# Moving per-token head norms onto matmuls and the second layer norm's normalisation onto ScalarE in the software-pipelined attention loop

A Trainium2 kernel in raw Bass, reviewed for correctness before it was run.

## The reference

~~~python
import numpy as np
import jax
import jax.numpy as jnp
def _softmax(x, axis=-1):
    return jax.nn.softmax(x, axis=axis)
def _gelu(x):
    return jax.nn.gelu(x, approximate=True)
def _silu(x):
    return jax.nn.silu(x)
def _sigmoid(x):
    return jax.nn.sigmoid(x)
def _layernorm(x, axis=-1, eps=1e-05):
    m = jnp.mean(x, axis=axis, keepdims=True)
    v = jnp.var(x, axis=axis, keepdims=True)
    return (x - m) / jnp.sqrt(v + eps)
def _scatter_add(tgt, idx, src, axis=0):
    return tgt.at[idx].add(src)
def _segment_sum(src, seg, n):
    return jax.ops.segment_sum(src, seg, n)
kernel_name = 'mk_adaln_d1_jaxref_r8_2fb08e'
def setup_inputs(seed: int=0):
    np.random.seed(seed)
    _w = jnp.asarray
    def _L0_attn_setup():
        import jax, jax.numpy as jnp
        import numpy as np
        B, T = (2, 256)
        DENSE = 128
        SPARSE = 128
        NH = 8
        HD = SPARSE // NH
        WINDOW = 64
        K = 32
        RANK = HD // 4
        GATE_THRESH = 0.2
        def _causal_window_indices(t_len, window):
            pos = jnp.arange(t_len)
            off = jnp.arange(window)
            idx = jnp.clip(pos[:, None] - off[None, :], 0, t_len - 1)
            mask = idx <= pos[:, None]
            return (idx, mask)
        def _dynamic_metric(field, w1, b1, w2, b2, base):
            sig = field.mean(axis=1)
            if field.shape[1] >= 8:
                sig = sig + field[:, ::8].mean(axis=1) * 0.5
            h = jax.nn.gelu(sig @ w1 + b1, approximate=False)
            mod = (h @ w2 + b2).reshape(field.shape[0], NH, HD)
            return jax.nn.softplus(base[None] + 0.1 * mod)
        key = jax.random.key(seed)
        ks = jax.random.split(key, 12)
        return {'x': jax.random.normal(ks[0], (B, T, DENSE), dtype=jnp.float32), 'enc_q': jax.random.normal(ks[1], (NH, DENSE, HD), dtype=jnp.float32) * 0.02, 'enc_v': jax.random.normal(ks[2], (NH, DENSE, HD), dtype=jnp.float32) * 0.02, 'metric_w1': jax.random.normal(ks[3], (SPARSE, SPARSE // 2), dtype=jnp.float32) * (1.0 / np.sqrt(SPARSE)), 'metric_b1': jnp.zeros((SPARSE // 2,), dtype=jnp.float32), 'metric_w2': jax.random.normal(ks[4], (SPARSE // 2, NH * HD), dtype=jnp.float32) * (1.0 / np.sqrt(SPARSE // 2)), 'metric_b2': jnp.zeros((NH * HD,), dtype=jnp.float32), 'base_metric': jnp.ones((NH, HD), dtype=jnp.float32) * 0.1, 'hebb_U': jax.random.normal(ks[5], (NH, HD, RANK), dtype=jnp.float32) * 0.01, 'hebb_V': jax.random.normal(ks[6], (NH, RANK, HD), dtype=jnp.float32) * 0.01, 'decoder': jax.random.normal(ks[7], (NH * HD, DENSE), dtype=jnp.float32) * 0.02}
    _L0_attn_in = _L0_attn_setup()
    def _L0_ffn_setup():
        import jax, jax.numpy as jnp
        import numpy as np
        B, L, H = (8, 256, 128)
        E, K, R = (8, 2, 64)
        def _gates(cls_tok, Wr):
            logits = cls_tok @ Wr.T
            top_vals, top_idx = jax.lax.top_k(logits, K)
            neg_inf = jnp.full_like(logits, -jnp.inf)
            rows = jnp.arange(logits.shape[0])[:, None]
            masked = neg_inf.at[rows, top_idx].set(top_vals)
            return jax.nn.softmax(masked, axis=-1)
        key = jax.random.key(seed)
        k1, k2, k3, k4 = jax.random.split(key, 4)
        x = jax.random.normal(k1, (B, L, H), dtype=jnp.float32)
        Wr = jax.random.normal(k2, (E, H), dtype=jnp.float32) * (1.0 / np.sqrt(H))
        A = jax.random.normal(k3, (E, R, H), dtype=jnp.float32) * (1.0 / np.sqrt(H))
        Bw = jax.random.normal(k4, (E, H, R), dtype=jnp.float32) * (1.0 / np.sqrt(R))
        return {'x': x, 'Wr': Wr, 'A': A, 'Bw': Bw}
    _L0_ffn_in = _L0_ffn_setup()
    _L0_c = _w((lambda *s: np.random.randn(*s).astype(np.float32) * 0.05)(8, 128))
    _L0_wmod = _w((lambda *s: np.random.randn(*s).astype(np.float32) * 0.05)(128, 6 * 128) * 128 ** (-0.5))
    _d = {'L0_attn_x': _L0_attn_in['x'], 'L0_attn_enc_q': _L0_attn_in['enc_q'], 'L0_attn_enc_v': _L0_attn_in['enc_v'], 'L0_attn_metric_w1': _L0_attn_in['metric_w1'], 'L0_attn_metric_b1': _L0_attn_in['metric_b1'], 'L0_attn_metric_w2': _L0_attn_in['metric_w2'], 'L0_attn_metric_b2': _L0_attn_in['metric_b2'], 'L0_attn_base_metric': _L0_attn_in['base_metric'], 'L0_attn_hebb_U': _L0_attn_in['hebb_U'], 'L0_attn_hebb_V': _L0_attn_in['hebb_V'], 'L0_attn_decoder': _L0_attn_in['decoder'], 'L0_ffn_Wr': _L0_ffn_in['Wr'], 'L0_ffn_A': _L0_ffn_in['A'], 'L0_ffn_Bw': _L0_ffn_in['Bw'], 'L0_c': _L0_c, 'L0_wmod': _L0_wmod}
    _x0 = _d['L0_attn_x']
    _d['L0_attn_x'] = jax.random.normal(jax.random.fold_in(jax.random.key(seed), 1), (8, 1024, 128), dtype=_x0.dtype)
    del _x0
    return _d
def reference(L0_attn_x, L0_attn_enc_q, L0_attn_enc_v, L0_attn_metric_w1, L0_attn_metric_b1, L0_attn_metric_w2, L0_attn_metric_b2, L0_attn_base_metric, L0_attn_hebb_U, L0_attn_hebb_V, L0_attn_decoder, L0_ffn_Wr, L0_ffn_A, L0_ffn_Bw, L0_c, L0_wmod):
    def _L0_attn_ref(x, enc_q, enc_v, metric_w1, metric_b1, metric_w2, metric_b2, base_metric, hebb_U, hebb_V, decoder):
        import jax, jax.numpy as jnp
        import numpy as np
        B, T = (2, 256)
        DENSE = 128
        SPARSE = 128
        NH = 8
        HD = SPARSE // NH
        WINDOW = 64
        K = 32
        RANK = HD // 4
        GATE_THRESH = 0.2
        def _causal_window_indices(t_len, window):
            pos = jnp.arange(t_len)
            off = jnp.arange(window)
            idx = jnp.clip(pos[:, None] - off[None, :], 0, t_len - 1)
            mask = idx <= pos[:, None]
            return (idx, mask)
        def _dynamic_metric(field, w1, b1, w2, b2, base):
            sig = field.mean(axis=1)
            if field.shape[1] >= 8:
                sig = sig + field[:, ::8].mean(axis=1) * 0.5
            h = jax.nn.gelu(sig @ w1 + b1, approximate=False)
            mod = (h @ w2 + b2).reshape(field.shape[0], NH, HD)
            return jax.nn.softplus(base[None] + 0.1 * mod)
        Bb, Tt, _ = x.shape
        query_sparse = jax.nn.relu(jnp.einsum('btd,nde->btne', x, enc_q))
        value_sparse = jax.nn.relu(jnp.einsum('btd,nde->btne', x, enc_v))
        metric = _dynamic_metric(query_sparse.reshape(Bb, Tt, NH * HD), metric_w1, metric_b1, metric_w2, metric_b2, base_metric)
        idx, mask = _causal_window_indices(Tt, WINDOW)
        idx_b = jnp.broadcast_to(idx[None], (Bb, Tt, WINDOW))
        batch_ix = jnp.arange(Bb)[:, None, None]
        outs = []
        for h in range(NH):
            q_h = query_sparse[:, :, h, :]
            v_h = value_sparse[:, :, h, :]
            m_h = metric[:, h][:, None, None, :]
            k_windows = q_h[:, idx, :]
            diff = k_windows - q_h[:, :, None, :]
            dist = jnp.sqrt((diff * diff * m_h).sum(axis=-1) + 1e-08)
            dist = jnp.where(mask[None], dist, jnp.inf)
            neg_d, loc = jax.lax.top_k(-dist, K)
            topd = -neg_d
            top_idx = jnp.take_along_axis(idx_b, loc, axis=2)
            infl = jnp.exp(-topd)
            infl = infl / (infl.sum(axis=-1, keepdims=True) + 1e-08)
            neighbor_v = v_h[batch_ix, top_idx]
            context = jnp.einsum('btk,btkd->btd', infl, neighbor_v)
            q_norm = jnp.linalg.norm(q_h, axis=-1, keepdims=True)
            gate = (q_norm > GATE_THRESH).astype(q_h.dtype)
            heb_mat = hebb_U[h] @ hebb_V[h]
            q_unit = q_h / jnp.maximum(q_norm, 1e-12)
            heb_ctx = q_unit @ heb_mat
            context = context + gate * 0.1 * heb_ctx
            outs.append(q_h * context)
        out_sparse = jnp.stack(outs, axis=2)
        return out_sparse.reshape(Bb, Tt, NH * HD) @ decoder
    def _L0_ffn_ref(x, Wr, A, Bw):
        import jax, jax.numpy as jnp
        import numpy as np
        B, L, H = (8, 256, 128)
        E, K, R = (8, 2, 64)
        def _gates(cls_tok, Wr):
            logits = cls_tok @ Wr.T
            top_vals, top_idx = jax.lax.top_k(logits, K)
            neg_inf = jnp.full_like(logits, -jnp.inf)
            rows = jnp.arange(logits.shape[0])[:, None]
            masked = neg_inf.at[rows, top_idx].set(top_vals)
            return jax.nn.softmax(masked, axis=-1)
        gates = _gates(x[:, 0, :], Wr)
        mid = jnp.einsum('blh,erh->belr', x, A)
        expert_out = jnp.einsum('belr,ehr->belh', mid, Bw)
        weighted = jnp.einsum('be,belh->blh', gates, expert_out)
        return x + weighted
    x = L0_attn_x
    mod = (_silu(L0_c) @ L0_wmod).reshape(L0_c.shape[0], 6, 1, -1)
    sa, ca, ga, sb, cb, gb = (mod[:, 0], mod[:, 1], mod[:, 2], mod[:, 3], mod[:, 4], mod[:, 5])
    ga = (2 * (ga >= 0) - 1) * jnp.maximum(jnp.abs(ga), 0.25)
    gb = (2 * (gb >= 0) - 1) * jnp.maximum(jnp.abs(gb), 0.25)
    h = _layernorm(x, axis=-1) * (1 + ca) + sa
    x = x + ga * _L0_attn_ref(h, L0_attn_enc_q, L0_attn_enc_v, L0_attn_metric_w1, L0_attn_metric_b1, L0_attn_metric_w2, L0_attn_metric_b2, L0_attn_base_metric, L0_attn_hebb_U, L0_attn_hebb_V, L0_attn_decoder)
    h = _layernorm(x, axis=-1) * (1 + cb) + sb
    x = x + gb * _L0_ffn_ref(h, L0_ffn_Wr, L0_ffn_A, L0_ffn_Bw)
    return x
_drawn_inputs = setup_inputs
def setup_inputs(seed=0):
    import zlib
    import numpy as np
    out = dict(_drawn_inputs(seed))
    spreads = {'L0_attn_metric_b1': (0.0, 2.0),
     'L0_attn_metric_b2': (0.0, 2.0),
     'L0_attn_base_metric': (0.10000000149011612, 0.6)}
    factors = {'L0_attn_enc_q': 8.0,
     'L0_attn_enc_v': 8.0,
     'L0_attn_metric_w1': 8.0,
     'L0_attn_metric_w2': 8.0,
     'L0_attn_hebb_U': 64.0,
     'L0_attn_hebb_V': 64.0,
     'L0_attn_decoder': 8.0}
    for name, (base, spread) in spreads.items():
        noise = np.random.default_rng([zlib.crc32(name.encode()), seed]).standard_normal(out[name].shape)
        drawn = base * np.exp(spread * noise) if base else spread * noise
        out[name] = jnp.asarray(drawn.astype(out[name].dtype))
    for name, factor in factors.items():
        out[name] = (out[name] * factor).astype(out[name].dtype)
    return out
~~~

## The kernel before

This version passed the check below.

Parts that the change does not touch are left out, as marked.

~~~python
from contextlib import ExitStack
import numpy as np
import concourse.bass as bass
from concourse import mybir
ALU = mybir.AluOpType
ACT = mybir.ActivationFunctionType
F32 = mybir.dt.float32
BF16 = mybir.dt.bfloat16
AX_X = mybir.AxisListType.X
P = 128
NB, T, D = 8, 1024, 128
NH, HD = 8, 16
WIN, TOPK = 64, 32
RANK = 4
NE, ER = 8, 64
NR, NG = 4, 2
TP = T + WIN
CH = P
NCH = NB * T // CH
CPB = T // CH
HALF = 512
VD = HD + 1
SW = 3 * WIN + 2 * HD
BIG = 1e30
GONE = -1e4
EPS_LN = 1e-5
GATE2 = 0.2 * 0.2
C_ID = 0
C_MASK = C_ID + P
C_UNF = C_MASK + SW
C_ROW = C_UNF + 2 * WIN
C_SELN = C_ROW + 3
C_SELQ = C_SELN + NG * NH
C_SELE = C_SELQ + NR * HD
C_BLK = C_SELE + HD
C_EXP = C_BLK + NG * NR
C_END = C_EXP + NE * ER
# ... lines 38 to 65 left out
def adaln_block(nc, x, encq, encv, w1, b1, w2, b2, base, hebu, hebv, dec, wr, amat, bmat, cin, wmod, consts, out):
    ctx = ExitStack()
    def sb(name, shape, dt=F32):
        return ctx.enter_context(nc.sbuf_tensor(name, shape, dt))
    def sem(name):
        return ctx.enter_context(nc.semaphore(name))
    with ctx:
# ... lines 73 to 132 left out
        sst = sb("sst", [P, 2, NG, SW])
        sqs = sb("sqs", [P, 2, NG, 3 * WIN])
        nst = sb("nst", [NH, 2, 3 * WIN])
        work = sb("work", [P, 2, NH * WIN])
        m8 = sb("m8", [P, NH, 8])
        wun = big[:, 0].rearrange("p s (h j) -> p s h j", h=NH)
        wts = big[:, 1].rearrange("p s (h t) -> p s h t", h=NH)
        vst = sb("vst", [P, 4, NH, 2, VD])
        qh = sb("qh", [P, 4, NH, 2 * HD])
        cst = sb("cst", [P, 2, NH, VD])
        den = sb("den", [P, 2, NH])
        rden = sb("rden", [P, 2, NH])
        qsq = sb("qsq", [P, NH * HD])
        n2 = sb("n2", [P, 2, NH])
        n2g = sb("n2g", [P, 2, NH])
        lnn = sb("lnn", [P, NH])
        rnn = sb("rnn", [P, 2, NH])
        gat = sb("gat", [P, 2, NH])
        hsc = sb("hsc", [P, NH])
        t1 = sb("t1", [P, NH * HD])
        t2 = sb("t2", [P, NH * HD])
        osp = sb("osp", [P, 2, NH * HD])
        oT = sb("oT", [P, 2, CH])
        xs = sb("xs", [P, 4, D])
        x2 = sb("x2", [P, 2, D])
        st_c = sb("st_c", [P, 6])
        mv_c = sb("mv_c", [P, 2, 2])
        lv_c = sb("lv_c", [P, 1])
        rs_c = sb("rs_c", [P, 2])
        n_c = sb("n_c", [P, 2, D])
        h2T = sb("h2T", [P, 2, CH])
        yo = sb("yo", [P, 2, D])
        psD = ctx.enter_context(nc.psum_tensor("psD", [P, 4, 512], F32))
        psW = ctx.enter_context(nc.psum_tensor("psW", [P, 2, 512], F32))
        psC = ctx.enter_context(nc.psum_tensor("psC", [P, 512], F32))
        psX = ctx.enter_context(nc.psum_tensor("psX", [P, 512], F32))
        pH = psD[:].rearrange("p r (g x) -> p (r g) x", g=NG)
        pQH = pH[:, :, 3 * WIN:SW]
        pV = psW[:, 1, 0:2 * P].rearrange("p (v x) -> p v x", v=2)
        pC = psC[:, 0:NH * 2 * VD]
        pO = psX[:, 2 * P:3 * P]
        pAtt = psX[:, 3 * P:4 * P]
        pN2 = psX[:, 0:P]
        pY = psX[:, P:2 * P]
        pN = psW[0:NH, 0, 0:3 * WIN]
        con_in = sem("con_in")
        c_in = sem("c_in")
        wq_in = sem("wq_in")
        wts_in = sem("wts_in")
        bias_set = sem("bias_set")
        bf_set = sem("bf_set")
        ec_ready = sem("ec_ready")
        sil_ready = sem("sil_ready")
        pmod_ready = sem("pmod_ready")
        modT_ready = sem("modT_ready")
        modn_ready = sem("modn_ready")
        dve_chain = sem("dve_chain")
        pool_chain = sem("pool_chain")
# ... lines 191 to 239 left out
        vst_ready = sem("vst_ready")
        qhs_ready = sem("qhs_ready")
        picked = sem("picked")
        square_done = sem("square_done")
        wsel_ready = sem("wsel_ready")
        w_ready = sem("w_ready")
        wt_ready = sem("wt_ready")
        wts_ready = sem("wts_ready")
        c_ready = sem("c_ready")
        cst_ready = sem("cst_ready")
        den_done = sem("den_done")
        rden_ready = sem("rden_ready")
        qsq_ready = sem("qsq_ready")
        n2_ready = sem("n2_ready")
        n2g_ready = sem("n2g_ready")
        lnn_done = sem("lnn_done")
        rnn_ready = sem("rnn_ready")
        mix_step = sem("mix_step")
        osp_ready = sem("osp_ready")
        po_ready = sem("po_ready")
        oT_ready = sem("oT_ready")
        att_ready = sem("att_ready")
        xs_in = [sem(f"xs_in{i}") for i in range(4)]
        x2_ready = sem("x2_ready")
        stc_ready = sem("stc_ready")
        mvc_ready = sem("mvc_ready")
        lnc_done = sem("lnc_done")
        rsc_ready = sem("rsc_ready")
        nc_ready = sem("nc_ready")
        pn2_ready = sem("pn2_ready")
        h2T_ready = sem("h2T_ready")
        y_ready = sem("y_ready")
        yo_ready = sem("yo_ready")
        out_in = [sem("out_in0"), sem("out_in1")]
        def need(eng, s, value):
            if isinstance(value, int) and value <= 0:
                return
            eng.wait_ge(s, value)
        def wait_alone(eng, s, value):
            if isinstance(value, int) and value <= 0:
# ... lines 280 to 283 left out
        ROWS_IN = 16 * (1 + NR + NG + NR)
        FIRST, LAST = -3, NCH + 2
        LOOP0, LOOP1, UNROLL = 5, 58, 4
        def steps(eng, step, routing=None):
            for i in range(FIRST, LOOP0):
                if routing and i <= 1:
# ... lines 290 to 296 left out
        def there(i, off):
            return not isinstance(i, int) or 0 <= i + off < NCH
        def column(k):
            return k * CH + (k // CPB) * WIN
        block = ctx.enter_context(nc.Block())
        @block.sync
        def _(sync):
# ... lines 304 to 316 left out
            with sync.Fori(4, 2 * NB - 3, 4) as n0:
                for u in range(4):
                    sync.wait_ge(xn_ready, n0 - 3 + u)
                    sync.dma_start(xp[:, u], xh[:, bass.ds(n0 + u, 1)].squeeze(1)).then_inc(xp_in[u], 16)
            xc = x.rearrange("(n p) d -> p n d", p=P)
            oc = out.rearrange("(n p) d -> p n d", p=P)
            def step(i, ph):
                k = i - 3
                if there(i, -3):
                    s = (ph - 3) % 2
                    sync.wait_ge(yo_ready, k + 1)
                    sync.dma_start(oc[:, bass.ds(k, 1)].squeeze(1), yo[:, s]).then_inc(out_in[s], 16)
                k, s = i + 3, (ph + 3) % 2
                if there(i, 3):
                    c0 = column(k)
                    need(sync, dist_ready, k - 1)
                    sync.dma_start(hst[:, s], hT_all[:, bass.ds(c0, 3 * WIN)]).then_inc(rows_in[s], 16)
                    for r in range(NR):
                        rows = slice(32 * r, 32 * r + HD + 1)
                        sync.dma_start(tst[rows, s, r], qT_all[rows, :, bass.ds(c0 + WIN, CH)]).then_inc(rows_in[s], 16)
                    sync.wait_ge(nst_ready, k + 1)
                    for g in range(NG):
                        sync.dma_start(sst[HD:P:32, s, g, 0:3 * WIN], nst[g:NH:NG, s]).then_inc(rows_in[s], 16)
                    for r in range(NR):
                        sync.dma_start(tst[32 * r + HD + 1:32 * r + HD + 2, s, r], nst[NG * r:NG * (r + 1), s, WIN:3 * WIN]).then_inc(rows_in[s], 16)
                k = i + 1
                if there(i, 1):
                    need(sync, att_ready, k - 3)
                    sync.dma_start(xs[:, (ph + 1) % 4], xc[:, bass.ds(k, 1)].squeeze(1)).then_inc(xs_in[(ph + 1) % 4], 16)
            sync.wait_ge(pads_ready, 2 * NB)
            sync.wait_ge(q_ready, 4 * NB)
# ... lines 348 to 350 left out
            for s in range(2):
                sync.wait_ge(out_in[s], 16 * NCH // 2)
        @block.gpsimd
        def _(pool):
            links = [0]
            def link(ins):
                links[0] += 1
                ins.then_inc(pool_chain, 1)
                pool.wait_ge(pool_chain, links[0])
            for col, value in enumerate((EPS_LN, 1e-8, 1.0, 0.0)):
                nc.gpsimd.memset(bias[:, col:col + 1], value).then_inc(bias_set, 1)
            nc.gpsimd.memset(udiag[:], 0.0).then_inc(ones_set, 1)
            for s in range(4):
                nc.gpsimd.memset(vst[:, s, :, :, HD:VD], 1.0).then_inc(ones_set, 1)
            nc.gpsimd.memset(tst[:], 0.0).then_inc(ones_set, 1)
            pool.wait_ge(con_in, 16)
            nc.gpsimd.tensor_copy(sst[:, :, :, 3 * WIN:3 * WIN + HD].rearrange("p s g e -> p (s g) e"),
                                  con[:, C_SELE:C_SELE + HD].unsqueeze(1).broadcast_to([P, 2 * NG, HD])).then_inc(ones_set, 1)
            nc.gpsimd.tensor_copy(ident_bf[:], ident).then_inc(bf_set, 1)
            nc.gpsimd.tensor_copy(mask_bf[:], con[:, C_MASK:C_MASK + SW]).then_inc(bf_set, 1)
            pool.wait_ge(wts_in, 16 * 13)
            pool.wait_ge(ones_set, 1)
            hk = NH * RANK
            for g in range(NG):
# ... lines 375 to 378 left out
            with pool.Fori(0, NB) as b:
                c0 = b * TP
                pool.wait_ge(hT_ready, 2 * b + 1)
                nc.gpsimd.tensor_copy(hT_all[:, bass.ds(c0, WIN)],
                                      hT_all[:, bass.ds(c0 + WIN, 1)].broadcast_to([P, WIN])).then_inc(pads_ready, 1)
                pool.wait_ge(q_ready, 4 * b + 2)
                nc.gpsimd.tensor_copy(qT_all[:, :, bass.ds(c0, WIN)],
                                      qT_all[:, :, bass.ds(c0 + WIN, 1)].broadcast_to([P, NG, WIN])).then_inc(pads_ready, 1)
            pool.wait_ge(aS_ready, 1)
            pool.wait_ge(pads_ready, 2 * NB)
            pool.wait_ge(q_ready, 4 * NB)
            def step(i, ph):
                k, s, s4 = i - 2, ph % 2, (ph - 2) % 4
                if there(i, -2):
                    q, hb = qh[:, s4, :, 0:HD], qh[:, s4, :, HD:2 * HD]
                    h3 = "p (h e) -> p h e"
                    pool.wait_ge(rnn_ready, k + 1)
                    nc.gpsimd.tensor_tensor(hsc[:], gat[:, s], rnn[:, s], ALU.mult).then_inc(mix_step, 1)
                    pool.wait_ge(mix_step, 4 * k + 1)
                    nc.gpsimd.tensor_tensor(t2[:].rearrange(h3, h=NH), hb, hsc[:].unsqueeze(2).broadcast_to([P, NH, HD]),
                                            ALU.mult).then_inc(mix_step, 1)
                    pool.wait_ge(rden_ready, k + 1)
                    nc.gpsimd.tensor_tensor(t1[:].rearrange(h3, h=NH), cst[:, s, :, 0:HD],
                                            rden[:, s].unsqueeze(2).broadcast_to([P, NH, HD]), ALU.mult).then_inc(mix_step, 1)
                    pool.wait_ge(mix_step, 4 * k + 3)
                    nc.gpsimd.tensor_tensor(t1[:], t1[:], t2[:], ALU.add).then_inc(mix_step, 1)
                    pool.wait_ge(mix_step, 4 * k + 4)
                    need(pool, po_ready, k - 1)
                    nc.gpsimd.tensor_tensor(osp[:, s].rearrange(h3, h=NH), t1[:].rearrange(h3, h=NH), q,
                                            ALU.mult).then_inc(osp_ready, 1)
                k, s, s4 = i - 1, (ph - 1) % 2, (ph - 1) % 4
                if there(i, -1):
                    need(pool, wt_ready, 8 * (k - 1))
                    for w in range(2):
                        pool.wait_ge(wsel_ready, 2 * k + 1 + w)
                        heads = slice(4 * w, 4 * w + 4)
                        nc.gpsimd.tensor_tensor(
                            wun[:, s, heads].rearrange("p h (v j) -> p h v j", v=2),
                            work[:, s].rearrange("p (h j) -> p h j", h=NH)[:, heads].unsqueeze(2).broadcast_to([P, 4, 2, WIN]),
                            unf.unsqueeze(1).broadcast_to([P, 4, 2, WIN]), ALU.mult).then_inc(w_ready, 1)
                k, s = i - 3, (ph - 3) % 2
                if there(i, -3):
                    wait_alone(pool, pn2_ready, k - 1)
                    wait_alone(pool, rsc_ready, k + 1)
                    nc.gpsimd.tensor_scalar(n_c[:, s], x2[:, s], mv_c[:, s, 0:1], rs_c[:, s:s + 1], ALU.subtract,
                                            ALU.mult).then_inc(nc_ready, 1)
                k, s = i - 1, (ph - 1) % 2
                if there(i, -1):
                    wait_alone(pool, n2_ready, k + 1)
                    nc.gpsimd.tensor_scalar(gat[:, s], n2[:, s], GATE2, 0.1, ALU.is_gt, ALU.mult).then_inc(n2g_ready, 1)
                    nc.gpsimd.tensor_scalar(n2g[:, s], n2[:, s], 1e-18, None, ALU.max).then_inc(n2g_ready, 1)
                k, s = i + 3, (ph + 3) % 2
                if there(i, 3):
                    b, c0 = k // CPB, column(k)
                    wait_alone(pool, dist_ready, k - 1)
                    win = qT_all[:, :, bass.ds(c0, 3 * WIN)]
                    nc.gpsimd.tensor_tensor(sst[:, s, :, 0:3 * WIN], win, aS[:, :, bass.ds(b, 1)].broadcast_to([P, NG, 3 * WIN]),
                                            ALU.mult).then_inc(s_ready, 1)
                    pool.wait_ge(s_ready, k + 1)
                    wait_alone(pool, pn_ready, k - 1)
                    nc.gpsimd.tensor_tensor(sqs[:, s], sst[:, s, :, 0:3 * WIN], win, ALU.mult).then_inc(opnd_ready, 1)
                k, s4 = i, ph % 4
                if there(i, 0):
                    pool.wait_ge(qhs_ready, k + 1)
                    need(pool, n2_ready, k)
                    nc.gpsimd.tensor_tensor(qsq[:].rearrange("p (h e) -> p h e", h=NH), qh[:, s4, :, 0:HD], qh[:, s4, :, 0:HD],
                                            ALU.mult).then_inc(qsq_ready, 1)
            def routing(i):
                if i == 0:
                    pool.wait_ge(r0_dve, 10)
                    for kt in range(2, 4):
                        nc.gpsimd.tensor_tensor(bsc[:, kt], b_sb[:, kt].unsqueeze(1).broadcast_to([P, NB, D]),
                                                gate_er[:, kt].unsqueeze(2).broadcast_to([P, NB, D]), ALU.mult).then_inc(bsc_ready, 1)
                if i == 1:
                    pool.wait_ge(pG_ready, 2)
            steps(pool, step, routing)
        @block.scalar
        def _(act):
            act.preload_act_table_set("natural_log_exp_and_others")
            act.wait_ge(c_in, 32)
            nc.scalar.activation(ec[:], c_sb[:], ACT.Exp, scale=-1.0).then_inc(ec_ready, 1)
            act.wait_ge(pmod_ready, 1)
            nc.scalar.activation(modT[:].rearrange("p j b -> p (j b)"), psC[:, 0:6 * NB], ACT.Copy).then_inc(modT_ready, 1)
            act.wait_ge(pmod_ready, 2)
            for j in range(2):
                nc.scalar.activation(modn[:, j * 384:(j + 1) * 384], psW[0:NB, j, 0:384], ACT.Copy).then_inc(modn_ready, 1)
            act.wait_ge(bias_set, 4)
            act.wait_ge(modT_ready, 2)
            act.wait_ge(con_in, 16)
            def invstd(n, u):
                act.wait_ge(mv_ready, 4 * n + 4)
                nc.scalar.activation(rs_p[:, u], mv_p[:, u, :, 1], ACT.Ln, bias=bias[:, 0:1]).then_inc(lnv_p, 1)
                act.wait_ge(lnv_p, n + 1)
                nc.scalar.activation(rs_p[:, u], rs_p[:, u], ACT.Exp, scale=-0.5).then_inc(rs_ready, 1)
            def columns(n):
                return bass.ds((n // 2) * TP + WIN + (n % 2) * HALF, HALF)
            def to_hT(n, u):
                b = n // 2
                act.wait_ge(pT_ready, n + 1)
                nc.scalar.activation(hT_all[:, columns(n)], psW[:, u % 2], ACT.Identity, bias=modT[:, 0, bass.ds(b, 1)],
                                     scale=modT[:, 1, bass.ds(b, 1)]).then_inc(hT_ready, 1)
            def to_q(n, u):
                for g in range(NG):
                    act.wait_ge(pq_ready, 2 * n + g + 1)
                    nc.scalar.activation(qT_all[:, g, columns(n)], psD[:, 2 * (u % 2) + g], ACT.Relu,
                                         bias=con[:, C_ROW + 2:C_ROW + 3],
                                         accum_out=qsum[:, g, u % 2, bass.ds(n // 2, 1)]).then_inc(q_ready, 1)
            invstd(0, 0)
            invstd(1, 1)
# ... lines 488 to 500 left out
            for g in range(NG):
                nc.scalar.activation(selheb[:, g, 1], psX[:, 256 + g * 64:320 + g * 64], ACT.Copy).then_inc(selheb_ready, 1)
            for s in range(2):
                nc.scalar.activation(sst[:, s, :, 3 * WIN + HD:SW], psX[:, 384:384 + NG * HD].rearrange("p (g e) -> p g e", g=NG),
                                     ACT.Copy).then_inc(selheb_ready, 1)
            act.wait_ge(pm1_ready, 1)
            nc.scalar.activation(h1[:], psX[0:64, 0:NB], ACT.Gelu, bias=b1_sb[:]).then_inc(h1_ready, 1)
            act.preload_act_table_set("natural_log_exp_and_others")
            act.wait_ge(p0_ready, 1)
            nc.scalar.activation(z8[:, 0:2].rearrange("p a b -> p (a b)"), psW[0:NB, 1, 0:256], ACT.Copy).then_inc(r0_act, 1)
            nc.scalar.activation(z8[:, 2], psW[0:NB, 1, 256:384], ACT.Relu).then_inc(r0_act, 1)
            act.wait_ge(r0_dve, 1)
            nc.scalar.activation(s8[:, 2], s8[:, 1], ACT.Ln).then_inc(r0_act, 1)
            act.wait_ge(r0_act, 3)
            nc.scalar.activation(s8[:, 3], s8[:, 2], ACT.Exp, scale=-0.5).then_inc(r0_act, 1)
            act.wait_ge(z_ready, 1)
            nc.scalar.activation(sp[:, 1], sp[:, 0], ACT.Abs).then_inc(sp_act, 1)
            act.wait_ge(sp_act, 1)
            nc.scalar.activation(sp[:, 2], sp[:, 1], ACT.Exp, scale=-1.0).then_inc(sp_act, 1)
            act.wait_ge(sp_dve, 1)
            nc.scalar.activation(sp[:, 4], sp[:, 3], ACT.Ln).then_inc(sp_act, 1)
            def routing(i):
                if i == -3:
                    act.wait_ge(r0_dve, 4)
                    nc.scalar.activation(s8[:, 7, 0:1], s8[:, 6, 1:2], ACT.Ln, bias=bias[0:NB, 0:1]).then_inc(r0_act, 1)
                    act.wait_ge(r0_act, 5)
                    nc.scalar.activation(s8[:, 7, 1:2], s8[:, 7, 0:1], ACT.Exp, scale=-0.5).then_inc(r0_act, 1)
                if i == -2:
                    act.wait_ge(r0_dve, 7)
                    nc.scalar.activation(s8[:, 11], s8[:, 8], ACT.Exp, bias=s8[:, 10, 0:1]).then_inc(r0_act, 1)
            def step(i, ph):
                k, s, s4 = i - 1, (ph - 1) % 2, (ph - 1) % 4
                if there(i, -1):
                    for w in range(2):
                        wk = work[:, s, w * 4 * WIN:(w + 1) * 4 * WIN]
                        act.wait_ge(picked, 16 * k + 15 + w)
                        nc.scalar.activation(wk, wk, ACT.Square).then_inc(square_done, 1)
                        act.wait_ge(square_done, 2 * k + 1 + w)
                        nc.scalar.activation(wk, wk, ACT.Exp, scale=-1.0).then_inc(wsel_ready, 1)
                k, s, s4 = i + 1, (ph + 1) % 2, (ph + 1) % 4
                if there(i, 1):
                    act.wait_ge(dist_ready, k + 1)
                    need(act, picked, 16 * (k - 2) + 4)
                    e = key[:, s].rearrange("p (h j) -> p h j", h=NH)
                    nc.scalar.activation(e[0:WIN], pH[0:WIN, :, 0:WIN], ACT.Relu).then_inc(outer_ready, 1)
                if there(i, -2):
                    act.wait_ge(po_ready, i - 1)
                    nc.scalar.activation(oT[:, ph % 2], pO, ACT.Copy).then_inc(oT_ready, 1)
                if there(i, 1):
                    nc.scalar.activation(e[WIN:P], pH[WIN:P, :, 2 * WIN:3 * WIN], ACT.Relu).then_inc(outer_ready, 1)
                def to_wts(w):
                    if there(i, -1):
                        act.wait_ge(wt_ready, 8 * (i - 1) + 4 * w + 4)
                        need(act, c_ready, i - 2)
                        nc.scalar.activation(wts[:, (ph - 1) % 2, 4 * w:4 * w + 4].rearrange("p h t -> p (h t)"), psW[:, w],
                                             ACT.Copy).then_inc(wts_ready, 1)
                to_wts(0)
                if there(i, -2):
                    act.wait_ge(att_ready, i - 1)
                    nc.scalar.activation(x2[:, ph % 2], pAtt, ACT.Copy).then_inc(x2_ready, 1)
                k, s, s4 = i + 1, (ph + 1) % 2, (ph + 1) % 4
                if there(i, 1):
                    need(act, osp_ready, k - 3)
                    nc.scalar.activation(qh[:, s4], pQH, ACT.Copy).then_inc(qhs_ready, 1)
                to_wts(1)
                k, s = i - 3, (ph - 3) % 2
                if there(i, -3):
                    b = k // CPB
                    act.wait_ge(pn2_ready, k + 1)
                    need(act, y_ready, k - 1)
                    nc.scalar.activation(h2T[:, s], pN2, ACT.Identity, bias=modT[:, 3, bass.ds(b, 1)],
                                         scale=modT[:, 4, bass.ds(b, 1)]).then_inc(h2T_ready, 1)
                k, s = i - 3, (ph - 3) % 2
                if there(i, -3):
                    act.wait_ge(y_ready, k + 1)
                    need(act, out_in[s], 16 * (k // 2))
                    nc.scalar.activation(yo[:, s], pY, ACT.Copy).then_inc(yo_ready, 1)
                k, s = i + 1, (ph + 1) % 2
                if there(i, 1):
                    act.wait_ge(d2_ready, k + 1)
                    nc.scalar.activation(key[:, s], key[:, s], ACT.Ln, bias=bias[:, 1:2]).then_inc(ln_done, 1)
                    act.wait_ge(ln_done, k + 1)
                    nc.scalar.activation(key[:, s], key[:, s], ACT.Exp, scale=0.25).then_inc(key_ready, 1)
                k, s = i - 1, (ph - 1) % 2
                if there(i, -1):
                    act.wait_ge(c_ready, k + 1)
                    need(act, osp_ready, k - 1)
                    pc = pC.rearrange("p (h v e) -> p h v e", h=NH, v=2)
                    nc.scalar.activation(cst[0:WIN, s], pc[0:WIN, :, 0], ACT.Copy).then_inc(cst_ready, 1)
                    nc.scalar.activation(cst[WIN:P, s], pc[WIN:P, :, 1], ACT.Copy).then_inc(cst_ready, 1)
                    act.wait_ge(n2g_ready, 2 * (k + 1))
                    nc.scalar.activation(lnn[:], n2g[:, s], ACT.Ln).then_inc(lnn_done, 1)
                    act.wait_ge(lnn_done, k + 1)
                    nc.scalar.activation(rnn[:, s], lnn[:], ACT.Exp, scale=-0.5).then_inc(rnn_ready, 1)
                k, s = i - 2, ph % 2
                if there(i, -2):
                    act.wait_ge(mvc_ready, k + 1)
                    nc.scalar.activation(lv_c[:], mv_c[:, s, 1:2], ACT.Ln, bias=bias[:, 0:1]).then_inc(lnc_done, 1)
                    act.wait_ge(lnc_done, k + 1)
                    nc.scalar.activation(rs_c[:, s:s + 1], lv_c[:], ACT.Exp, scale=-0.5).then_inc(rsc_ready, 1)
                k, s = i + 3, (ph + 3) % 2
                if there(i, 3):
                    act.wait_ge(pn_ready, k + 1)
                    need(act, rows_in[s], ROWS_IN * (k // 2))
                    nc.scalar.activation(nst[:, s], pN, ACT.Copy).then_inc(nst_ready, 1)
                k, s4 = i + 2, (ph + 2) % 4
                if there(i, 2):
                    act.wait_ge(v_ready, k + 1)
                    need(act, c_ready, k - 3)
                    nc.scalar.activation(vst[:, s4, :, :, 0:HD], pV.rearrange("p v (h e) -> p h v e", h=NH),
                                         ACT.Relu).then_inc(vst_ready, 1)
            steps(act, step, routing)
        @block.vector
        def _(dve):
            links = [0]
            def link(ins):
                links[0] += 1
                ins.then_inc(dve_chain, 1)
                dve.wait_ge(dve_chain, links[0])
            v = nc.vector
            dve.wait_ge(ec_ready, 1)
            link(v.tensor_scalar(ec[:], ec[:], 1.0, None, ALU.add))
            link(v.reciprocal(ec[:], ec[:]))
            v.tensor_tensor(sil[:], c_sb[:], ec[:], ALU.mult).then_inc(sil_ready, 1)
# ... lines 625 to 653 left out
            def every_8th(b):
                dve.wait_ge(q_ready, 4 * b + 4)
                v.tensor_reduce(qsum8[:, :, bass.ds(b, 1)], qT_all[:, :, bass.ds(b * TP + WIN, T // 8, step=8)],
                                AX_X, ALU.add).then_inc(qsum8_ready, 1)
            stats(0, 0)
            stats(1, 1)
# ... lines 660 to 683 left out
            v.scalar_tensor_tensor(out=sig[:], in0=qsum8[:], scalar=0.5 * 8 / T, in1=sig[:], op0=ALU.mult,
                                   op1=ALU.add).then_inc(sig_ready, 1)
            def gate_weights(pr):
                dve.wait_ge(pgate_ready, pr + 1)
# ... lines 688 to 739 left out
            dve.wait_ge(r0_act, 6)
            v.tensor_scalar(z8[:, 8], z8[:, 7], s8[:, 6, 0:1], s8[:, 7, 1:2], ALU.subtract, ALU.mult).then_inc(r0_dve, 1)
            dve.wait_ge(r0_pe, 3)
            link(v.tensor_tensor(h0T[:], psX[:, 136:136 + NB], modT[:, 4], ALU.mult))
            v.tensor_tensor(h0T[:], h0T[:], modT[:, 3], ALU.add).then_inc(r0_dve, 1)
            def routing(i):
                if i == -1:
# ... lines 747 to 749 left out
                    link(v.max(s8[:, 9], lg))
                    v.tensor_scalar(s8[:, 10, 0:1], s8[:, 9, 0:1], -1.0, None, ALU.mult).then_inc(r0_dve, 1)
                    link(v.tensor_scalar(s8[:, 12], lg, s8[:, 9, 1:2], None, ALU.is_gt))
                    link(v.tensor_scalar(s8[:, 13], lg, s8[:, 9, 1:2], None, ALU.is_equal))
# ... lines 754 to 765 left out
                    link(v.reciprocal(s8[:, 19, 1:2], s8[:, 19, 0:1]))
                    v.tensor_scalar(s8[:, 20], s8[:, 18], s8[:, 19, 1:2], None, ALU.mult).then_inc(r0_dve, 1)
                    dve.wait_ge(r0_pe, 5)
                    v.tensor_copy(gateT[:], psX[0:NE, 152:152 + NB]).then_inc(r0_dve, 1)
# ... lines 770 to 772 left out
                    for kt in range(2):
                        v.tensor_tensor(bsc[:, kt], b_sb[:, kt].unsqueeze(1).broadcast_to([P, NB, D]),
                                        gate_er[:, kt].unsqueeze(2).broadcast_to([P, NB, D]), ALU.mult).then_inc(bsc_ready, 1)
                if i == 1:
                    expert_matrices(0)
            def expert_matrices(half):
# ... lines 779 to 783 left out
                v.tensor_tensor(g_b[:, four], g_b[:, four], mI[:], ALU.mult).then_inc(gb_ready, 1)
            def rounds(i, ph, rnd, between=None, late=None):
                s = ph % 2
                src = key[:, s] if rnd == 0 else work[:, s]
# ... lines 788 to 796 left out
                    if late and half == 1:
                        late()
                    for h in range(4 * half, 4 * half + 4):
                        cols = slice(h * WIN, (h + 1) * WIN)
                        last = v.match_replace(work[:, s, cols], m8[:, h], src[:, cols], GONE)
                    last.then_inc(picked, 1)
            def step(i, ph):
                if there(i, 0):
                    dve.wait_ge(key_ready, i + 1)
                    rounds(i, ph, 0, lambda: wait_alone(dve, w_ready, 2 * (i - 1)))
                    if isinstance(i, int) and i == 1:
                        expert_matrices(1)
                k, s = i - 1, (ph - 1) % 2
                if there(i, -1):
                    dve.wait_ge(qsq_ready, k + 1)
                    need(dve, n2g_ready, 2 * (k - 1))
                    v.tensor_reduce(n2[:, s], qsq[:].rearrange("p (h e) -> p h e", h=NH), AX_X, ALU.add).then_inc(n2_ready, 1)
                if there(i, 0):
                    rounds(i, ph, 1)
                k, s = i + 1, (ph + 1) % 2
                if there(i, 1):
                    dve.wait_ge(qhs_ready, k + 1)
                    e = key[:, s].rearrange("p (h j) -> p h j", h=NH)
                    v.scalar_tensor_tensor(out=e, in0=pH[:, :, WIN:2 * WIN], scalar=0.0, in1=e, op0=ALU.max, op1=ALU.min).then_inc(d2_ready, 1)
                if there(i, 0):
                    rounds(i, ph, 2)
                if there(i, -2):
                    dve.wait_ge(x2_ready, i - 1)
                    v.bn_stats(st_c[:], x2[:, ph % 2]).then_inc(stc_ready, 1)
                def between():
                    if there(i, -2):
                        wait_alone(dve, stc_ready, i - 1)
                        wait_alone(dve, nc_ready, i - 3)
                        v.bn_aggr(mv_c[:, ph % 2], st_c[:]).then_inc(mvc_ready, 1)
                    if there(i, -1):
                        s = (ph - 1) % 2
                        dve.wait_ge(cst_ready, 2 * i)
                        need(dve, rden_ready, i - 2)
                        v.tensor_scalar(den[:, s], cst[:, s, :, HD], 1e-8, None, ALU.add).then_inc(den_done, 1)
                def late():
                    if there(i, -1):
# ... lines 838 to 846 left out
        def _(pe):
# ... lines 848 to 952 left out
            def step(i, ph):
# ... lines 954 to 972 left out
                if there(i, -2):
# ... lines 974 to 976 left out
                    mm(pAtt, ident, xs[:, x4], start=True, stop=False)
                    mm(pAtt, oT[:, s], dec_b[:, bass.ds(k // CPB, 1)].squeeze(1), start=False, stop=True).then_inc(att_ready, 1)
                weights_T(1)
                k, s = i - 3, (ph - 3) % 2
                if there(i, -3):
                    pe.wait_ge(nc_ready, k + 1)
                    need(pe, x2_ready, min(k + 2, NCH) if isinstance(k, int) else k + 2)
                    nc.tensor.transpose(pN2, n_c[:, s], ident).then_inc(pn2_ready, 1)
                k, s, s4 = i - 1, (ph - 1) % 2, (ph - 1) % 4
                if there(i, -1):
# ... lines 987 to 994 left out
                                  vst[:, s4, h].rearrange("p v e -> p (v e)"), start=True, stop=True)
                    last.then_inc(c_ready, 1)
                k, s = i - 3, (ph - 3) % 2
                if there(i, -3):
                    pe.wait_ge(h2T_ready, k + 1)
                    mm(pY, ident, x2[:, s], start=True, stop=False)
                    mm(pY, h2T[:, s], g_b[:, bass.ds(k // CPB, 1)].squeeze(1), start=False, stop=True).then_inc(y_ready, 1)
                k, s = i + 3, (ph + 3) % 2
                if there(i, 3):
                    pe.wait_ge(opnd_ready, k + 1)
                    need(pe, nst_ready, k)
                    need(pe, wts_ready, 2 * (k - 3))
                    for g in range(NG):
                        last = mm(pN, seln[:, g], sqs[:, s, g], start=(g == 0), stop=(g == NG - 1))
                    last.then_inc(pn_ready, 1)
                k, s = i + 2, (ph + 2) % 2
                if there(i, 2):
                    pe.wait_ge(rows_in[s], ROWS_IN * (k // 2) + ROWS_IN)
                    need(pe, vst_ready, k)
                    need(pe, wts_ready, 2 * (k - 2))
                    for v in range(2):
                        last = mm(pV[:, v], hst[:, s, v * WIN:(v + 2) * WIN], encv_sb[:], start=True, stop=True)
                    last.then_inc(v_ready, 1)
                    need(pe, d2_ready, k)
                    for r in range(NR):
                        last = distances(s, r)
                    last.then_inc(dist_ready, 1)
            steps(pe, step, routing)
def kernel(**inputs):
# ... lines 1024 to 1053 left out
    args = [nc.dram_tensor(k, v.shape, F32, kind="ExternalInput").ap() for k, v in arrays.items()]
    args.append(nc.dram_tensor("out_0", (NB * T, D), F32, kind="ExternalOutput").ap())
# ... lines 1056 to 1059 left out
~~~

## The change

The change takes work off GpSimd and VectorE. ScalarE now squares the raw query window into `sqs`. The metric is folded into a small per-chunk selector `selm`, so one set of squares feeds both the weighted norms `pN` and the plain per-token norms `pNN`, which replaces the `qsq` product and its VectorE reduction. The second layer norm's normalisation also moves from GpSimd to ScalarE, as `x * rstd + (-mean * rstd)`. `n2`, `n2g` and `gat` grow to four slots because they are now produced several steps before use.

~~~diff
--- before.py
+++ after.py
@@ -141,14 +141,14 @@
         qh = sb("qh", [P, 4, NH, 2 * HD])
         cst = sb("cst", [P, 2, NH, VD])
         den = sb("den", [P, 2, NH])
         rden = sb("rden", [P, 2, NH])
-        qsq = sb("qsq", [P, NH * HD])
-        n2 = sb("n2", [P, 2, NH])
-        n2g = sb("n2g", [P, 2, NH])
+        selm = sb("selm", [P, 2, NG, NH])
+        n2 = sb("n2", [P, 4, NH])
+        n2g = sb("n2g", [P, 4, NH])
         lnn = sb("lnn", [P, NH])
         rnn = sb("rnn", [P, 2, NH])
-        gat = sb("gat", [P, 2, NH])
+        gat = sb("gat", [P, 4, NH])
         hsc = sb("hsc", [P, NH])
         t1 = sb("t1", [P, NH * HD])
         t2 = sb("t2", [P, NH * HD])
         osp = sb("osp", [P, 2, NH * HD])
@@ -157,8 +157,10 @@
         x2 = sb("x2", [P, 2, D])
         st_c = sb("st_c", [P, 6])
         mv_c = sb("mv_c", [P, 2, 2])
         lv_c = sb("lv_c", [P, 1])
+        nm_c = sb("nm_c", [P, 1])
+        nb_c = sb("nb_c", [P, 1])
         rs_c = sb("rs_c", [P, 2])
         n_c = sb("n_c", [P, 2, D])
         h2T = sb("h2T", [P, 2, CH])
         yo = sb("yo", [P, 2, D])
@@ -174,8 +176,9 @@
         pAtt = psX[:, 3 * P:4 * P]
         pN2 = psX[:, 0:P]
         pY = psX[:, P:2 * P]
         pN = psW[0:NH, 0, 0:3 * WIN]
+        pNN = psW[:, 0, 3 * WIN:3 * WIN + NH]
         con_in = sem("con_in")
         c_in = sem("c_in")
         wq_in = sem("wq_in")
         wts_in = sem("wts_in")
@@ -248,9 +251,12 @@
         c_ready = sem("c_ready")
         cst_ready = sem("cst_ready")
         den_done = sem("den_done")
         rden_ready = sem("rden_ready")
-        qsq_ready = sem("qsq_ready")
+        sq_ready = sem("sq_ready")
+        nm_done = sem("nm_done")
+        nb_done = sem("nb_done")
+        rs_done = sem("rs_done")
         n2_ready = sem("n2_ready")
         n2g_ready = sem("n2g_ready")
         lnn_done = sem("lnn_done")
         rnn_ready = sem("rnn_ready")
@@ -263,9 +269,8 @@
         x2_ready = sem("x2_ready")
         stc_ready = sem("stc_ready")
         mvc_ready = sem("mvc_ready")
         lnc_done = sem("lnc_done")
-        rsc_ready = sem("rsc_ready")
         nc_ready = sem("nc_ready")
         pn2_ready = sem("pn2_ready")
         h2T_ready = sem("h2T_ready")
         y_ready = sem("y_ready")
@@ -392,9 +397,9 @@
                 if there(i, -2):
                     q, hb = qh[:, s4, :, 0:HD], qh[:, s4, :, HD:2 * HD]
                     h3 = "p (h e) -> p h e"
                     pool.wait_ge(rnn_ready, k + 1)
-                    nc.gpsimd.tensor_tensor(hsc[:], gat[:, s], rnn[:, s], ALU.mult).then_inc(mix_step, 1)
+                    nc.gpsimd.tensor_tensor(hsc[:], gat[:, s4], rnn[:, s], ALU.mult).then_inc(mix_step, 1)
                     pool.wait_ge(mix_step, 4 * k + 1)
                     nc.gpsimd.tensor_tensor(t2[:].rearrange(h3, h=NH), hb, hsc[:].unsqueeze(2).broadcast_to([P, NH, HD]),
                                             ALU.mult).then_inc(mix_step, 1)
                     pool.wait_ge(rden_ready, k + 1)
@@ -415,35 +420,23 @@
                         nc.gpsimd.tensor_tensor(
                             wun[:, s, heads].rearrange("p h (v j) -> p h v j", v=2),
                             work[:, s].rearrange("p (h j) -> p h j", h=NH)[:, heads].unsqueeze(2).broadcast_to([P, 4, 2, WIN]),
                             unf.unsqueeze(1).broadcast_to([P, 4, 2, WIN]), ALU.mult).then_inc(w_ready, 1)
-                k, s = i - 3, (ph - 3) % 2
-                if there(i, -3):
-                    wait_alone(pool, pn2_ready, k - 1)
-                    wait_alone(pool, rsc_ready, k + 1)
-                    nc.gpsimd.tensor_scalar(n_c[:, s], x2[:, s], mv_c[:, s, 0:1], rs_c[:, s:s + 1], ALU.subtract,
-                                            ALU.mult).then_inc(nc_ready, 1)
-                k, s = i - 1, (ph - 1) % 2
-                if there(i, -1):
-                    wait_alone(pool, n2_ready, k + 1)
-                    nc.gpsimd.tensor_scalar(gat[:, s], n2[:, s], GATE2, 0.1, ALU.is_gt, ALU.mult).then_inc(n2g_ready, 1)
-                    nc.gpsimd.tensor_scalar(n2g[:, s], n2[:, s], 1e-18, None, ALU.max).then_inc(n2g_ready, 1)
                 k, s = i + 3, (ph + 3) % 2
                 if there(i, 3):
                     b, c0 = k // CPB, column(k)
                     wait_alone(pool, dist_ready, k - 1)
-                    win = qT_all[:, :, bass.ds(c0, 3 * WIN)]
-                    nc.gpsimd.tensor_tensor(sst[:, s, :, 0:3 * WIN], win, aS[:, :, bass.ds(b, 1)].broadcast_to([P, NG, 3 * WIN]),
-                                            ALU.mult).then_inc(s_ready, 1)
-                    pool.wait_ge(s_ready, k + 1)
+                    nc.gpsimd.tensor_tensor(sst[:, s, :, 0:3 * WIN], qT_all[:, :, bass.ds(c0, 3 * WIN)],
+                                            aS[:, :, bass.ds(b, 1)].broadcast_to([P, NG, 3 * WIN]), ALU.mult).then_inc(s_ready, 1)
                     wait_alone(pool, pn_ready, k - 1)
-                    nc.gpsimd.tensor_tensor(sqs[:, s], sst[:, s, :, 0:3 * WIN], win, ALU.mult).then_inc(opnd_ready, 1)
-                k, s4 = i, ph % 4
-                if there(i, 0):
-                    pool.wait_ge(qhs_ready, k + 1)
-                    need(pool, n2_ready, k)
-                    nc.gpsimd.tensor_tensor(qsq[:].rearrange("p (h e) -> p h e", h=NH), qh[:, s4, :, 0:HD], qh[:, s4, :, 0:HD],
-                                            ALU.mult).then_inc(qsq_ready, 1)
+                    nc.gpsimd.tensor_tensor(selm[:, s], seln, aS[:, :, bass.ds(b, 1)].broadcast_to([P, NG, NH]),
+                                            ALU.mult).then_inc(opnd_ready, 1)
+                k, s4 = i + 1, (ph + 1) % 4
+                if there(i, 1):
+                    wait_alone(pool, n2_ready, k + 1)
+                    wait_alone(pool, rnn_ready, k - 3)
+                    nc.gpsimd.tensor_scalar(gat[:, s4], n2[:, s4], GATE2, 0.1, ALU.is_gt, ALU.mult).then_inc(n2g_ready, 1)
+                    nc.gpsimd.tensor_scalar(n2g[:, s4], n2[:, s4], 1e-18, None, ALU.max).then_inc(n2g_ready, 1)
             def routing(i):
                 if i == 0:
                     pool.wait_ge(r0_dve, 10)
                     for kt in range(2, 4):
@@ -536,8 +529,12 @@
                         act.wait_ge(picked, 16 * k + 15 + w)
                         nc.scalar.activation(wk, wk, ACT.Square).then_inc(square_done, 1)
                         act.wait_ge(square_done, 2 * k + 1 + w)
                         nc.scalar.activation(wk, wk, ACT.Exp, scale=-1.0).then_inc(wsel_ready, 1)
+                k, s = i + 3, (ph + 3) % 2
+                if there(i, 3):
+                    need(act, pn_ready, k - 1)
+                    nc.scalar.activation(sqs[:, s], qT_all[:, :, bass.ds(column(k), 3 * WIN)], ACT.Square).then_inc(sq_ready, 1)
                 k, s, s4 = i + 1, (ph + 1) % 2, (ph + 1) % 4
                 if there(i, 1):
                     act.wait_ge(dist_ready, k + 1)
                     need(act, picked, 16 * (k - 2) + 4)
@@ -569,13 +566,8 @@
                     act.wait_ge(pn2_ready, k + 1)
                     need(act, y_ready, k - 1)
                     nc.scalar.activation(h2T[:, s], pN2, ACT.Identity, bias=modT[:, 3, bass.ds(b, 1)],
                                          scale=modT[:, 4, bass.ds(b, 1)]).then_inc(h2T_ready, 1)
-                k, s = i - 3, (ph - 3) % 2
-                if there(i, -3):
-                    act.wait_ge(y_ready, k + 1)
-                    need(act, out_in[s], 16 * (k // 2))
-                    nc.scalar.activation(yo[:, s], pY, ACT.Copy).then_inc(yo_ready, 1)
                 k, s = i + 1, (ph + 1) % 2
                 if there(i, 1):
                     act.wait_ge(d2_ready, k + 1)
                     nc.scalar.activation(key[:, s], key[:, s], ACT.Ln, bias=bias[:, 1:2]).then_inc(ln_done, 1)
@@ -587,29 +579,50 @@
                     need(act, osp_ready, k - 1)
                     pc = pC.rearrange("p (h v e) -> p h v e", h=NH, v=2)
                     nc.scalar.activation(cst[0:WIN, s], pc[0:WIN, :, 0], ACT.Copy).then_inc(cst_ready, 1)
                     nc.scalar.activation(cst[WIN:P, s], pc[WIN:P, :, 1], ACT.Copy).then_inc(cst_ready, 1)
+                k, s = i - 3, (ph - 3) % 2
+                if there(i, -3):
+                    act.wait_ge(y_ready, k + 1)
+                    need(act, out_in[s], 16 * (k // 2))
+                    nc.scalar.activation(yo[:, s], pY, ACT.Copy).then_inc(yo_ready, 1)
+                k, s, s4 = i - 1, (ph - 1) % 2, (ph - 1) % 4
+                if there(i, -1):
                     act.wait_ge(n2g_ready, 2 * (k + 1))
-                    nc.scalar.activation(lnn[:], n2g[:, s], ACT.Ln).then_inc(lnn_done, 1)
+                    nc.scalar.activation(lnn[:], n2g[:, s4], ACT.Ln).then_inc(lnn_done, 1)
                     act.wait_ge(lnn_done, k + 1)
                     nc.scalar.activation(rnn[:, s], lnn[:], ACT.Exp, scale=-0.5).then_inc(rnn_ready, 1)
                 k, s = i - 2, ph % 2
                 if there(i, -2):
                     act.wait_ge(mvc_ready, k + 1)
                     nc.scalar.activation(lv_c[:], mv_c[:, s, 1:2], ACT.Ln, bias=bias[:, 0:1]).then_inc(lnc_done, 1)
+                    nc.scalar.activation(nm_c[:], mv_c[:, s, 0:1], ACT.Copy, scale=-1.0).then_inc(nm_done, 1)
+                k3, s3 = i + 3, (ph + 3) % 2
+                if there(i, 3):
+                    act.wait_ge(pn_ready, k3 + 1)
+                    need(act, n2g_ready, 2 * (k3 - 3))
+                    nc.scalar.activation(n2[:, (ph + 3) % 4], pNN, ACT.Copy, scale=-2.0).then_inc(n2_ready, 1)
+                if there(i, -2):
                     act.wait_ge(lnc_done, k + 1)
-                    nc.scalar.activation(rs_c[:, s:s + 1], lv_c[:], ACT.Exp, scale=-0.5).then_inc(rsc_ready, 1)
-                k, s = i + 3, (ph + 3) % 2
+                    nc.scalar.activation(rs_c[:, s:s + 1], lv_c[:], ACT.Exp, scale=-0.5).then_inc(rs_done, 1)
                 if there(i, 3):
-                    act.wait_ge(pn_ready, k + 1)
-                    need(act, rows_in[s], ROWS_IN * (k // 2))
-                    nc.scalar.activation(nst[:, s], pN, ACT.Copy).then_inc(nst_ready, 1)
+                    need(act, rows_in[s3], ROWS_IN * (k3 // 2))
+                    nc.scalar.activation(nst[:, s3], pN, ACT.Copy).then_inc(nst_ready, 1)
+                if there(i, -2):
+                    act.wait_ge(nm_done, k + 1)
+                    act.wait_ge(rs_done, k + 1)
+                    nc.scalar.activation(nb_c[:], nm_c[:], ACT.Identity, bias=bias[:, 3:4], scale=rs_c[:, s:s + 1]).then_inc(nb_done, 1)
                 k, s4 = i + 2, (ph + 2) % 4
                 if there(i, 2):
                     act.wait_ge(v_ready, k + 1)
                     need(act, c_ready, k - 3)
                     nc.scalar.activation(vst[:, s4, :, :, 0:HD], pV.rearrange("p v (h e) -> p h v e", h=NH),
                                          ACT.Relu).then_inc(vst_ready, 1)
+                k, s = i - 2, ph % 2
+                if there(i, -2):
+                    act.wait_ge(nb_done, k + 1)
+                    need(act, pn2_ready, k - 1)
+                    nc.scalar.activation(n_c[:, s], x2[:, s], ACT.Identity, bias=nb_c[:], scale=rs_c[:, s:s + 1]).then_inc(nc_ready, 1)
             steps(act, step, routing)
         @block.vector
         def _(dve):
             links = [0]
@@ -805,13 +818,8 @@
                     dve.wait_ge(key_ready, i + 1)
                     rounds(i, ph, 0, lambda: wait_alone(dve, w_ready, 2 * (i - 1)))
                     if isinstance(i, int) and i == 1:
                         expert_matrices(1)
-                k, s = i - 1, (ph - 1) % 2
-                if there(i, -1):
-                    dve.wait_ge(qsq_ready, k + 1)
-                    need(dve, n2g_ready, 2 * (k - 1))
-                    v.tensor_reduce(n2[:, s], qsq[:].rearrange("p (h e) -> p h e", h=NH), AX_X, ALU.add).then_inc(n2_ready, 1)
                 if there(i, 0):
                     rounds(i, ph, 1)
                 k, s = i + 1, (ph + 1) % 2
                 if there(i, 1):
@@ -1003,10 +1011,13 @@
                 if there(i, 3):
                     pe.wait_ge(opnd_ready, k + 1)
                     need(pe, nst_ready, k)
                     need(pe, wts_ready, 2 * (k - 3))
+                    pe.wait_ge(sq_ready, k + 1)
                     for g in range(NG):
-                        last = mm(pN, seln[:, g], sqs[:, s, g], start=(g == 0), stop=(g == NG - 1))
+                        mm(pN, selm[:, s, g], sqs[:, s, g], start=(g == 0), stop=(g == NG - 1))
+                    for g in range(NG):
+                        last = mm(pNN, sqs[:, s, g, WIN:3 * WIN], seln[:, g], start=(g == 0), stop=(g == NG - 1))
                     last.then_inc(pn_ready, 1)
                 k, s = i + 2, (ph + 2) % 2
                 if there(i, 2):
                     pe.wait_ge(rows_in[s], ROWS_IN * (k // 2) + ROWS_IN)
~~~

## The check

The check is the build for the chip, then a run in the instruction-level simulator with its race detector on. The run must end, and the outputs must be finite and agree with the reference within bounds. The ways it can end:

A. it passes
B. a data race: two accesses to the same memory (SBUF, PSUM or DRAM) that nothing orders, a PSUM bank conflict among them
C. a semaphore race: a wait that different increments can meet, or an increment or clear that is not ordered with a wait and can change what the wait sees
D. deadlock or hang: instructions wait on each other for ever, whether the build finds the cycle, the simulator stops, or the run times out
E. NaN or inf turns up in an output or on the way
F. wrong values: finite, but they differ from the reference by more than the check allows
G. a read of memory that was never written or still holds another tile's data, or an access out of bounds
H. the build refuses the kernel: no space, an operand or instruction that the hardware rules do not allow, or a check of the builder such as low-precision accumulation
I. the chip stops the program with an error

## The review, before the run

**Least trusted: ScalarE's new read of `qT_all`.** The line is `nc.scalar.activation(sqs[:, s], qT_all[:, :, bass.ds(column(k), 3 * WIN)], ACT.Square)`. Its only wait is `need(act, pn_ready, k - 1)`, which vanishes for the first chunks.

At i = -3, k = 0, it reads columns 0..191. Columns 64..191 were written by ScalarE. They are ordered: VectorE's `every_8th` waits `q_ready` up to 32, then feeds `sig`, PE and `pm1_ready`, which ScalarE waits on.

Columns 0..63 are the pad of batch 0, written by GpSimd and signalled only by `pads_ready`. GpSimd and sync wait `pads_ready, 2 * NB`. The old reader of this window was GpSimd, behind that wait.

The shown ScalarE waits before this read include `bias_set`, `modT_ready`, `pm1_ready`, `p0_ready`, `r0_dve`, `z_ready` and `sp_dve`. None appears to descend from a GpSimd instruction after the pad copy. The routing chain's semaphores name only DVE, ACT and PE. GpSimd's next signals after the pads are `s_ready`, which nothing waits for now, and `opnd_ready`, which reaches ScalarE through `pn_ready`, after this Square.

In time the pad copy runs long before, so values would be right, but no visible edge orders the two. Later pad chunks (k = 8, 16, …) are covered through `opnd_ready` → `pn_ready` → ScalarE. Only an unshown `pads_ready` wait on ScalarE, PE or VectorE would close k = 0.

**`sst`, with GpSimd's own `s_ready` wait dropped.** `selm` follows `sst` on GpSimd and signals `opnd_ready`. PE, `pn_ready`, `nst_ready` and the sync row DMA follow. This relies on in-order completion on one engine, which the code already uses (`ones_set, 1`). Safe.

**`sqs` and `selm`, two slots.** Both writers wait for `pn_ready` k-1, meaning chunk k-2 is consumed. PE waits both `opnd_ready` and `sq_ready` at k+1. Safe.

**`pNN` in bank `psW[:, 0]`.** It uses columns 192..199, beside `pN` in 0..191. The `pN` group closes before `pNN` starts, so clearing written-bits loses no sum; the Trainium skill's PSUM page says a first matmul clears bits and not data. ScalarE reads `pNN` before copying `pN`. Transposes into this bank next step need `w_ready`, which follows the next step's ScalarE work. Safe.

**`n2`, `n2g`, `gat`, four slots.**
- `n2[k]` is written at step k-3 and read at k-1. Its overwrite at k+1 waits `n2g_ready` 2(k+1).
- `n2g` is read at k+1. Its overwrite at k+3 waits `rnn_ready` k+1.
- `gat` is read at k+2 through `s4 = (ph - 2) % 4` and overwritten at k+3.

**Normalisation.** `lnc_done`, `nm_done`, `rs_done` and `nb_done` each reach k+1 once per chunk, and every same-engine read of a fresh result waits. `x2` is ordered through `mvc_ready`. `n_c` reuse waits `pn2_ready` k-1. `mv_c` reuse still waits `nc_ready` i-3, and both ScalarE reads precede that increment.

**Waits that carried order for others.**
- `qhs_ready` on GpSimd is replaced by `rnn_ready`, issued later on ScalarE.
- `rden` reuse remains ordered through `osp_ready` → `cst` → `cst_ready`.
- The moved `yo` copy still precedes `rnn`.

**Deadlock.** At step i PE's `pN` needs ScalarE's `sqs` and second `to_wts`, both issued before ScalarE waits `pn_ready`. GpSimd needs `n2_ready` i+2, produced at step i-2. PE's `nc_ready` comes from ScalarE's previous step. No cycle.

**Numerics and shapes.** `seln` is not shown, but scale -2.0 fits a -0.5 selector with `aS` = -2·metric. `sqs[:, s, g, WIN:3 * WIN]` gives 128 tokens by 8 heads in the right order. The norms round slightly differently from the cross term, so self-distances may shift a little. SBUF shrinks a little, and semaphores grow by two.

Chances: A 33%, B 53%, C 2%, D 3%, E 1%, F 4%, G 1%, H 3%, I 0%.

Forecast: B.

## The result

The version failed with a data race.

~~~text
RaceCondition: Single-core race (core 0)
READ(qT_all) without proper synchronization with prior op WRITE(qT_all) which is Pool instruction #24, but this READ is only synchronized with Pool instructions through #22.
Prior Instruction I-573 :  PL TensorCopy out=[dt.float32@qT_all_set:R[Pool_tmp_576][[17408, 128], [8704, 2], [1, 64]]] in=[dt.float32@qT_all_set:R[Pool_tmp_574][[17408, 128], [8704, 2], [0, 64]]]  update:S[pads_ready]++1
Current Instruction I-1393 : ACT Activation out=[dt.float32@sqs_set:[[768, 128], [1, 384]]] in=[dt.float32@qT_all_set:[[17408, 128], [8704, 2], [1, 192]], 0, 1, 0] func=ActivationFunctionType.Square  update:S[sq_ready]++1
~~~

## The repair

A later version passed the same check. Against the failing version:

~~~diff
--- before.py
+++ after.py
@@ -616,18 +616,19 @@
                     act.wait_ge(v_ready, k + 1)
                     need(act, c_ready, k - 3)
                     nc.scalar.activation(vst[:, s4, :, :, 0:HD], pV.rearrange("p v (h e) -> p h v e", h=NH),
                                          ACT.Relu).then_inc(vst_ready, 1)
                 k, s = i - 2, ph % 2
                 if there(i, -2):
                     act.wait_ge(nb_done, k + 1)
                     need(act, pn2_ready, k - 1)
                     nc.scalar.activation(n_c[:, s], x2[:, s], ACT.Identity, bias=nb_c[:], scale=rs_c[:, s:s + 1]).then_inc(nc_ready, 1)
+            act.wait_ge(pads_ready, 2 * NB)
             steps(act, step, routing)
         @block.vector
         def _(dve):
             links = [0]
             def link(ins):
                 links[0] += 1
                 ins.then_inc(dve_chain, 1)
                 dve.wait_ge(dve_chain, links[0])
             v = nc.vector
~~~

## Why

**The fault.** The change moves the squaring of the query window from GpSimd to ScalarE:

`nc.scalar.activation(sqs[:, s], qT_all[:, :, bass.ds(column(k), 3 * WIN)], ACT.Square).then_inc(sq_ready, 1)`

The only wait added with it is `need(act, pn_ready, k - 1)`. That guards reuse of `sqs`, not the data in `qT_all`. For k = 0 the value is -1, and `need` returns without a wait when the value is not positive.

**Which accesses meet.** The first step is i = -3, so k = i + 3 = 0 and `column(0)` is 0. The Square reads columns 0 to 191 of both groups. The tool's read shows this: offset 0 and pattern `[8704, 2], [1, 192]`, with 8704 = NB * TP = 8 * 1088.

Columns 64 to 191 come from ScalarE's own `to_q`. Columns 0 to 63 are the left pad of batch 0, written by GpSimd in `nc.gpsimd.tensor_copy(qT_all[:, :, bass.ds(c0, WIN)], ...).then_inc(pads_ready, 1)`. The tool's write is a Pool TensorCopy of shape `[8704, 2], [1, 64]` that updates `pads_ready`, so it is this copy. Trip b writes columns 1088b to 1088b + 63, so only b = 0 overlaps the read.

**Why nothing orders them.** ScalarE did not wait on `pads_ready` before the step loop. Its path through VectorE does not carry that order either. `every_8th` waits only on `q_ready` and reads from `b * TP + WIN`, past the pad. So ScalarE knew of Pool instructions only through #22, while the write is #24.

In the version before, the squares were taken on GpSimd, behind its own `pool.wait_ge(pads_ready, 2 * NB)`. Moving the read to another engine left that wait behind.

Chunks after k = 0 get the order indirectly. GpSimd passes its pad wait before it signals `opnd_ready`. PE then raises `pn_ready`, and ScalarE waits `pn_ready` at 1 within step -3. The race is therefore at the first chunk.

**The repair.** It adds one line, `act.wait_ge(pads_ready, 2 * NB)`, before `steps(act, step, routing)`. Each of the NB = 8 trips increments the semaphore twice, so it reaches exactly 16 when every pad copy is complete. The wait is a true edge from writer to reader, so it cures the race rather than silencing the check.

It adds no cycle. The pad loop waits on `hT_ready` and `q_ready`, which ScalarE signals before the step loop, and the repaired version passed. The diff contains no other change.

**Not settled.** The path by which ScalarE knew of Pool instructions through #22 is not traced here, because parts of the prologue are left out. The failing run also does not say whether the simulator's values would have been right.

## On a chip

The hazard is real on a chip but probably rarely visible: the Trainium skill's architecture overview says that engines run their own instruction streams and synchronise only through semaphores, so nothing makes ScalarE wait for the pad. In the code the copy into the pad of batch 0 waits for the second `q_ready` increment and none after it, while the Square comes after a chain that needs all the `q_ready` increments, so the copy would normally be long finished. If it were late, `sqs` and then `pN` would hold wrong squares in the pad columns of the first chunk, which stand for clipped copies of token 0 that the reference does count; no hardware run is shown.

## The review in hindsight

The review was right, and named the failing pair exactly. The deciding step was to ask who writes each part of the window that ScalarE now reads, instead of stopping at the slot guard: "Columns 0..63 are the pad of batch 0, written by GpSimd and signalled only by `pads_ready`."

It had noted that `need(act, pn_ready, k - 1)` vanishes for the first chunks, and checked that the chain through VectorE covers `q_ready` but not the pads. It also kept apart timing, which looked harmless, and order, which was missing.

The remaining chance on A was tied to a `pads_ready` wait in left-out lines. The tool's "only synchronized with Pool instructions through #22" shows that no such edge reached ScalarE. The other areas that it closed as safe are consistent with the repaired version passing with that single added line.

## What to carry to other kernels

When an operation moves to another engine, list every writer of its inputs and find a wait on the new engine for each; waits in the old engine's stream do not move with it. Treat edge columns such as pads as a separate writer, and work out conditional waits at the first trip, where a reuse guard can vanish. A long delay between a writer and a reader on different engines is not an order: the race detector asks for a semaphore path.
